# A change to a kernel

A Trainium2 kernel in raw Bass. Each change is traced through the code before it is run; then its result is given, and at the end why.

## The inputs

From the reference program:

~~~python
kernel_name = 'mk_adaln_d2_jaxref_r8_f4f94f'
~~~

The reference program's inputs, by name, type and shape:

~~~text
L0_attn_hidden_states: float32 [8, 512, 128]
L0_attn_Wq: float32 [128, 1024]
L0_attn_Wk: float32 [128, 256]
L0_attn_Wv: float32 [128, 256]
L0_attn_Wo: float32 [1024, 128]
L0_ffn_gate_w: float32 [8, 128]
L0_ffn_w1: float32 [8, 128, 512]
L0_ffn_w2: float32 [8, 512, 128]
L0_c: float32 [8, 128]
L0_wmod: float32 [128, 768]
L1_attn_w_q: float32 [128, 128]
L1_attn_w_k: float32 [128, 128]
L1_attn_w_v: float32 [128, 128]
L1_attn_w_o: float32 [128, 128]
L1_attn_rel_emb: float32 [65, 8]
L1_ffn_W1: float32 [8, 128, 512]
L1_ffn_b1: float32 [8, 512]
L1_ffn_W2: float32 [8, 512, 128]
L1_ffn_b2: float32 [8, 128]
L1_ffn_Wr: float32 [128, 8]
L1_ffn_br: float32 [8]
L1_c: float32 [8, 128]
L1_wmod: float32 [128, 768]
~~~

## The kernel

This version passes the check below. Parts that the changes do not touch are left out, as marked.

~~~python
from contextlib import ExitStack
import concourse.bass as bass
import numpy as np
from concourse import mybir
F32 = mybir.dt.float32
BF16 = mybir.dt.bfloat16
U32 = mybir.dt.uint32
ALU = mybir.AluOpType
ACT = mybir.ActivationFunctionType
AX = mybir.AxisListType
P = 128
B, S, D = 8, 512, 128
NT = S // P
BANK = 512
H0, KV0, HD0 = 16, 4, 64
PAIRS = H0 // 2
H1, HD1 = 16, 8
RMAX = 32
# ... lines 19 to 24 stand in the diff
HALF = 4
EPS = 1e-5
NEG = -1e30
BAND_E0 = P + CH
BAND_W = BAND_E0 + P
KP = KV0 // 2
VW = KV0 * HD0
CW = 3 * P
NU = H0 // GRP * NT
MAX, BV, AUX, CTX = 4, 5, 6, 7
# ... lines 35 to 38 left out
PARTS_K, PARTS_Q = (0, 0, 1, 1, 0, 2), (0, 1, 0, 1, 2, 0)
# ... lines 40 to 42 left out
NG = H1 // GRP
# ... lines 44 to 46 left out
QUAD = 32
QG = P // QUAD
QC = CH // QG
TABLES1 = 2 * S + 4 * D + BAND_W + (NCH + 2) * P + 1 + HD1
FOLDS = QG * QUAD + QC + QC * QC
SLOTS = 256
TILES = 2 * B * S // SLOTS + E - 1
TILES_OF = B * S // SLOTS
# ... lines 55 to 63 left out
        self.engine, self.seen = engine, {}
    def wait_ge(self, sem, value):
        if value > self.seen.get(sem.name, 0):
            self.engine.wait_ge(sem, value)
            self.seen[sem.name] = value
# ... lines 69 to 79 left out
        self.of = of
# ... lines 81 to 95 left out
def rope_tables(seq, dim, pick_even):
    inv = 1.0 / np.float32(10000.0) ** (np.arange(0, dim, 2, dtype=np.float32) / np.float32(dim))
    ang = np.arange(seq, dtype=np.float32)[:, None] * inv.astype(np.float32)[None, :]
    cos, sin = np.cos(ang), np.sin(ang)
    if pick_even:
        cos = np.concatenate([cos, cos], -1)[:, 0::2]
        sin = np.concatenate([sin, sin], -1)[:, 0::2]
    sign = np.where(np.arange(dim) % 2 == 0, 1.0, -1.0)[:, None]
    return np.repeat(cos.T, 2, 0).astype(np.float32), (sign * np.repeat(sin.T, 2, 0)).astype(np.float32)
SWAP = [p ^ 1 for p in range(32)]
def shape_constants():
    c0, s0 = rope_tables(S, HD0, True)
    c1, s1 = rope_tables(S, HD1, False)
    p = np.arange(P)
    out = {
# ... lines 111 to 117 stand in the diff
    fold = np.zeros((P, QG, QUAD), np.float32)
    fold[p, p // QUAD, p % HD1] = 1.0
    out["folds"] = np.concatenate([
        fold.reshape(P, -1), p[:, None] // HD1 % QC == np.arange(QC)[None, :],
        np.tile(np.eye(QC).reshape(1, -1), (P, 1))], 1).astype(np.float32)
    out["before"] = (p[:, None] < p[None, :]).astype(np.float32)
    n = np.arange(NT)
    out["table2"] = np.concatenate([
        np.tile(np.arange(E) * B * S + 1, (P, NT)),
        (np.arange(2)[:, None] * B * S + n[None, :] * P).reshape(1, -1) + p[:, None],
        np.tile(np.arange(TILES_OF) * SLOTS, (P, 1)),
        np.tile(np.arange(TILES), (P, 1))], 1).astype(np.float32)
    empty = np.zeros((SLOTS, ROW), np.uint32)
    empty[:, D] = 2 * B * S
    out["empty"] = empty.view(np.float32)
    keep = np.ones((P, NT * E), np.float32)
# ... lines 134 to 136 left out
def band_index():
    i = np.arange(CH)[:, None]
    e = np.arange(BAND_W)[None, :] - BAND_E0
    return np.clip(e - i, -RMAX, 0) + RMAX
def build(nc, t, out):
    ctx = ExitStack()
    with ctx:
        def sb(name, shape, dt=F32):
            return ctx.enter_context(nc.sbuf_tensor(name, shape, dt))
        def semaphore(name):
            return ctx.enter_context(nc.semaphore(name))
        psum = ctx.enter_context(nc.psum_tensor("psum", [P, 8, BANK], F32))
# ... lines 149 to 153 left out
        ident = sb("ident", [P, P])
        ident_bf = sb("ident_bf", [P, P], BF16)
        neg_ident = sb("neg_ident", [P, P], BF16)
        ones_bf = sb("ones_bf", [P, P], BF16)
        ones_col = sb("ones_col", [P, QUAD])
        folds = sb("folds", [P, FOLDS])
        fold = folds[:, 0:QG * QUAD].rearrange("p (t d) -> p t d", t=QG)
        own_query = folds[:, QG * QUAD:QG * QUAD + QC]
        own_copy = folds[:, QG * QUAD + QC:].rearrange("p (a j) -> p a j", a=QC)
        causal = sb("causal", [P, P], BF16)
        modc = sb("modc", [P, 2, B])
        mod_e = sb("mod_e", [P, 2, B])
# ... lines 166 to 172 stand in the diff
        rope_a = sb("rope_a", [P, 2, S])
        rope_b = sb("rope_b", [P, 2, S])
        raw = sb("raw", [P, 2, S])
        ctx_sum = sb("ctx_sum", [P, 2, 2, BANK])
        gmax = sb("gmax", [P, NT])
# ... lines 178 to 189 left out
        def carve(shape, restart=False):
            if restart:
                Arena.at = 0
            n = int(np.prod(shape))
# ... lines 194 to 227 left out
        y_at = back_at + 10 * BANK + NT * GRP
# ... lines 229 to 234 left out
        Arena.at = tables_at
# ... lines 236 to 241 left out
        scratch = [arena[:, select_at:select_at + SELECT], prob[:, 0, 0:SELECT]]
        prob1, qx = [], prob[:, :, :].rearrange("p z (h s) -> p z h s", h=GRP)
# ... lines 244 to 246 left out
        gm = [a.rearrange("p (c w h j) -> p c w h j", c=NCH, w=2, h=GRP)
              for a in (carve([BANK // 2]), rope_b[:, 1, 0:BANK // 2])]
        Arena.at = back_at
        prob1.append(carve([4, BANK]))
        prob1.append(carve([6, BANK]))
        ctx_recip = carve([NT * GRP])
        assert Arena.at == y_at
        part = place(part_at, [2, 3, S // 2]).bitcast(BF16)
        v_head = place(fetched_at, [2, NT * H1, QUAD])
        assert acc_end <= tables_at - QC * S
        q_copies = arena[:, tables_at - QC * S:tables_at].rearrange("p (a s) -> p a s", a=QC)
        qf = rope_a[:, 1, :]
        ctx_grp = ctx_sum[:, 0, 0, :]
# ... lines 260 to 265 stand in the diff
            small[:, 2 * E + k * NT * E:2 * E + (k + 1) * NT * E].rearrange("p (n e) -> p n e", n=NT)
            for k in range(1, 9))
        rw = [rw0, rw1]
        ngt = small[:, 2 * E + 9 * NT * E:2 * E + 9 * NT * E + NT]
        class Left:
            at = 0
        def leave(shape):
            n = int(np.prod(shape))
# ... lines 274 to 290 left out
        earlier = leave([P // 2]).bitcast(BF16)
# ... lines 292 to 295 left out
        high, low = leave([NT]), leave([NT])
# ... lines 297 to 299 left out
        more = lists[:, 0:E * TILES_OF].rearrange("p (e k) -> p e k", e=E)
# ... lines 301 to 310 left out
        Arena.at = H1 * S + S
        y_sum = carve([2, SLOTS // P, D])
        y_out = carve([SENT, SLOTS // P, D])
        both = carve([B, 2, NT, D])
        parts_dram = nc.dram_tensor("qk_parts", (B, 2, P, 3, S), BF16, kind="Internal").ap()
        q_dram = nc.dram_tensor("q_copies", (B, QUAD, H1, S), F32, kind="Internal").ap()
# ... lines 317 to 323 left out
        def y_of(r):
            g, x = divmod(r, E)
# ... lines 326 to 333 left out
        def scores_of(u):
            i, k0 = u["i"], u["k0"]
            banks = 1 + i // 2
            a = psum[:, k0:k0 + 2 * banks, :].rearrange("p (z k) c -> p z (k c)", z=2)[:, :, 0:(i + 1) * 2 * P]
            return a.rearrange("p z (j c) -> p z j c", c=2 * P)
        def prob_of(u):
            a = prob[:, u["n"] % 2, 0:(u["i"] + 1) * BANK]
# ... lines 341 to 498 left out
        for b in range(B):
# ... lines 500 to 520 left out
            if b == HALF + 1:
                places = [(1, behind), (2, between), (5, behind), (5, behind), (6, between), (7, behind), (9, behind),
                          (9, behind), (10, between), (11, behind)]
                for k, f in enumerate(select(0)):
                    at, where = places[k % len(places)]
# ... lines 526 to 542 left out
        def keys_out(b, at=0):
            add("parts_out", what="key", b=b, at=at)
        def queries_out(b, at=0):
            add("parts_out", what="query", b=b, at=at)
        def copy_out(b, a, at=0):
            add("copy_out", b=b, a=a, at=at)
        def stack(what, b, r, at=0):
            add("stack", what=what, b=b, r=r, at=at)
        def qload(a, q, at=0):
# ... lines 552 to 770 left out
        d_ident, d_c, d_wmod, d_x0, d_x, d_w0, d_wo, d_w1, d_first, d_zero, d_router, d_fill, d_table2 = (
            semaphore(n) for n in ("d_ident", "d_c", "d_wmod", "d_x0", "d_x", "d_w0", "d_wo", "d_w1", "d_first", "d_zero",
                                   "d_router", "d_fill", "d_table2"))
        d_ff0 = [semaphore(f"d_ff0_{x}") for x in range(HALF)]
        d_ff0 += [d_ff0[HALF - 1]] * (E - HALF)
        d_rows = [semaphore(f"d_rows{h}") for h in range(2)]
        d_fetched = [[semaphore(f"d_fetched{f}_{x}") for x in range(E)] for f in range(2)]
        d_added = [semaphore(f"d_added{b}") for b in range(B)]
        d_acc = [semaphore(f"d_acc{z}") for z in range(ABUFS)]
        d_parts = {w: semaphore(f"d_parts_{w}") for w in ("key", "query")}
        d_qf = semaphore("d_qf")
        d_qx = [semaphore(f"d_qx{z}") for z in range(2)]
        d_stack = [{w: semaphore(f"d_stack_{w}{z}") for w in ("key", "query")} for z in range(2)]
        d_out = [semaphore(f"d_out{b}") for b in range(B)]
        d_sent = [semaphore(f"d_sent{z}") for z in range(2)]
        d_pack = [semaphore(f"d_pack{z}") for z in range(PACKS)]
        d_got = [semaphore(f"d_got{z}") for z in range(SENT)]
        d_y = [semaphore(f"d_y{z}") for z in range(SENT)]
        d_both = [semaphore(f"d_both{b}") for b in range(B)]
        tables_ready, row_ready, tiles_ready = (semaphore(n) for n in ("tables_ready", "row_ready", "tiles_ready"))
        turn2_full, got_ready, up2_full, hid2_done, down2_full, y2_drained, y2_ready, out_ready = (
            semaphore(n) for n in ("turn2_full", "got_ready", "up2_full", "hid2_done", "down2_full", "y2_drained",
                                   "y2_ready", "out_ready"))
        meet = semaphore("meet")
        mod_exp, silu_ready, mod_full, mod_ready, consts_ready = (
            semaphore(n) for n in ("mod_exp", "silu_ready", "mod_full", "mod_ready", "consts_ready"))
        aux_full, aux_drained, pool_done, dve_chain = (
# ... lines 798 to 803 stand in the diff
        colmax_ready = {"v": colmax_dve, "a": colmax_act}
        scored1, colmax1_dve, colmax1_act, max_full, max_done, shifted1, prob1_ready = (
            semaphore(n) for n in ("scored1", "colmax1_dve", "colmax1_act", "max_full", "max_done", "shifted1",
                                   "prob1_ready"))
        colmax1_ready = {"v": colmax1_dve, "a": colmax1_act}
        bv_full, bv_done, folded, ctx1_drained = (
            semaphore(n) for n in ("bv_full", "bv_done", "folded", "ctx1_drained"))
        r_shift, r_exp, router_done, e_shift, e_exp, rw_ready = (
            semaphore(n) for n in ("r_shift", "r_exp", "router_done", "e_shift", "e_exp", "rw_ready"))
        rows_full, xin_done, up_full, hid_done, down_full, y_done = (
            semaphore(n) for n in ("rows_full", "xin_done", "up_full", "hid_done", "down_full", "y_done"))
        band_ready, slots_chosen = (semaphore(n) for n in ("band_ready", "slots_chosen"))
# ... lines 816 to 823 left out
        with nc.Block() as block:
            @block.sync
            def _(sp):
                w = Waits(sp)
                sp.dma_start(xn[:, 0:NT, :], x_tok[:, 0:NT, :]).then_inc(d_x0, 16)
                sp.dma_start(ident[:, :], t["ident"]).then_inc(d_ident, 16)
# ... lines 830 to 833 left out
                sp.dma_start(causal_f, t["causal"]).then_inc(d_x, 16)
# ... lines 835 to 838 left out
                for h in range(2):
                    sp.dma_start(added_rows[h].rearrange("(b r) d -> b r d", b=HALF),
                                 t["zeros"].unsqueeze(0).to_broadcast([HALF, S, D])).then_inc(d_zero, 16)
                for e in range(E + 1):
                    sp.dma_start(sent_tiles[e * TILES_OF:(e + 1) * TILES_OF],
                                 t["empty"].unsqueeze(0).to_broadcast([TILES_OF, SLOTS, ROW])).then_inc(d_fill, 16)
                for s in order.steps:
# ... lines 846 to 887 left out
                    elif s.kind == "stack":
                        b, what, r = s["b"], s["what"], s["r"]
                        which, pp, stack = ((0, PARTS_K[r], k_st) if what == "key" else (1, PARTS_Q[r], q_st))
# ... lines 891 to 900 left out
                    elif s.kind == "qload":
# ... lines 902 to 908 left out
                        sp.dma_start(qx[QUAD * q:QUAD * (q + 1), a % 2, :, q * P:(q + 1) * P],
                                     q_dram[b, :, GRP * g:GRP * (g + 1), q * P:(q + 1) * P]).then_inc(d_qx[a % 2], 16)
# ... lines 911 to 946 left out
            def _(pe):
                w = Waits(pe)
                def mm(o, lhsT, rhs, start, stop=True):
                    return pe.matmul(o, lhsT, rhs, start=start, stop=stop, skip_group_check=True)
# ... lines 951 to 966 left out
                def down2(t2):
                    w.wait_ge(y2_drained, t2 - 1)
                    for c in range(FC):
                        w.wait_ge(hid2_done, FC * t2 + c + 1)
                        for h in range(SLOTS // P):
                            ins = mm(psum[:, 5 + 2 * (t2 % 2), h * P:(h + 1) * P], hid1[:, t2 % 2, c, h * P:(h + 1) * P],
# ... lines 973 to 981 left out
                def modulation(rows):
                    for n, (L, j) in enumerate(rows):
                        ins = mm(psum[:, CTX, (L * 6 + j) * B:(L * 6 + j + 1) * B], wmod[:, L, j * D:(j + 1) * D],
                                 modc[:, L, :], start=(L + j == 0))
                    ins.then_inc(mod_full, 1)
                for s in order.steps:
# ... lines 988 to 990 left out
                    elif k == "xload":
# ... lines 992 to 995 left out
                        for n in range(NT):
                            ins = pe.transpose(psum[:, b % 4, n * P:(n + 1) * P], xn[:, b * NT + n, :], ident[:, :])
# ... lines 998 to 1004 left out
                    elif k == "tokens":
# ... lines 1006 to 1009 left out
                        for n in range(NT):
                            ins = pe.transpose(psum[:, AUX, n * P:(n + 1) * P],
                                               xT[:, b * S + n * P:b * S + (n + 1) * P], ident[:, :])
                        ins.then_inc(aux_full, 1)
                    elif k == "norm":
# ... lines 1015 to 1017 left out
                        for n in range(NT):
                            ins = pe.transpose(psum[:, AUX, n * P:(n + 1) * P], tok[:, n, :], ident[:, :])
                        ins.then_inc(aux_full, 1)
                    elif k == "project":
# ... lines 1022 to 1028 left out
                        mm(psum[:, AUX, :], weight, hT[:, b % 2 if L else 0, :], True).then_inc(aux_full, 1)
                    elif k == "value0":
                        w.wait_ge(aux_drained, max(s.aux, drained(normed_h[0, "a", s["b"]])))
                        for n in (2 * s["half"], 2 * s["half"] + 1):
                            ins = mm(psum[:, AUX, (n % 2) * 256:(n % 2 + 1) * 256], hT[:, 0, n * P:(n + 1) * P], wv,
                                     start=(n % 2 == 0))
                        ins.then_inc(aux_full, 1)
                    elif k == "scores":
# ... lines 1037 to 1042 left out
                                                 rotated[0, "key", b, m].pool))
                        for j in range(i + 1):
                            for par in range(2):
                                rows = slice(HD0 * par, HD0 * (par + 1))
                                mm(scores_of(u)[:, par, j, :].rearrange("p (a q) -> p a q", a=2),
# ... lines 1048 to 1056 stand in the diff
                        n = u["n"]
                        by, value = cm_at[n]
                        w.wait_ge(colmax_ready[by], value)
                        w.wait_ge(ctx_drained, n - 2)
                        w.wait_ge(max0_done, n)
                        for h in range(GRP):
                            ins = mm(psum[:, CTX, h * P:(h + 1) * P], colmax[:, n % 2, h * P:(h + 1) * P],
                                     ident_bf[:, :], start=(h == 0))
                        ins.then_inc(max0_full, 1)
                    elif k == "shift":
# ... lines 1067 to 1073 stand in the diff
                                ins = mm(scores_of(u)[:, par, j:j + nj, a * P:(a + 1) * P],
                                         rowmax[:, n % 2, h:h + 1].to_broadcast([P, P]),
                                         neg_ident[:, :].unsqueeze(1).to_broadcast([P, nj, P]), False)
                        ins.then_inc(shifted, 1)
                    elif k == "values":
                        u = s["u"]
                        b, m, i, n = (u[x] for x in ("b", "m", "i", "n"))
                        w.wait_ge(prob_ready, n + 1)
                        w.wait_ge(aux_drained, drained(value_of[b, 1]))
                        w.wait_ge(ctx_drained, n)
                        w.wait_ge(max0_done, min(n + 3, UNITS))
                        for j in range(i + 1):
                            for c in range(3):
                                for h in range(GRP):
                                    d0 = HD0 * (2 * m + h // 2) + QUAD * c
                                    ins = mm(psum[QUAD * h:QUAD * (h + 1), CTX, c * P:(c + 1) * P],
                                             v0[b % 2][:, j, d0:d0 + QUAD] if c < 2 else ones_col[:, :],
                                             prob_of(u)[:, h // 2, j, h % 2 * P:(h % 2 + 1) * P], start=(j + c == 0))
                        ins.then_inc(ctx_full, 1)
                    elif k == "scores1":
                        u = s["u"]
                        b, g, i, h0, nh, n = (u[x] for x in ("b", "g", "i", "h0", "nh", "n"))
                        W = nh * P
# ... lines 1097 to 1101 left out
                        mm(slot(n)[:, i * W:(i + 1) * W], ident_bf[:, :],
                           causal[:, :].unsqueeze(1).to_broadcast([P, nh, P]), True)
                        for j in range(i + 1):
                            for a in range(nh):
                                h = GRP * g + h0 + a
                                mm(slot(n)[:, j * W + a * P:j * W + (a + 1) * P],
# ... lines 1108 to 1110 left out
                        for r in range(4):
                            for q, c, before in band_round(r, i):
                                keys = slice(QUAD * q, QUAD * (q + 1))
                                ins = mm(chunk(slot(n)[keys, (i - before) * W:(i - before + 1) * W], c).rearrange(
# ... lines 1115 to 1119 left out
                    elif k == "maxima1":
# ... lines 1121 to 1126 left out
                        for a in range(u["nh"]):
                            ins = mm(psum[:, MAX, a * P:(a + 1) * P], colmax[:, n % 2, a * P:(a + 1) * P],
                                     ident_bf[:, :], start=(a == 0))
                        ins.then_inc(max_full, 1)
                    elif k == "shift1":
                        u = s["u"]
                        i, nh, n = u["i"], u["nh"], u["n"]
                        W = nh * P
                        w.wait_ge(max_done, n + 1)
                        for j in range(0, i + 1, BANK // W):
                            nj = min(BANK // W, i + 1 - j)
                            for a in range(nh):
                                for q in range(QG):
                                    keys = slice(QUAD * q, QUAD * (q + 1))
                                    ins = mm(slot(n)[keys, j * W:(j + nj) * W].rearrange("p (j c) -> p j c", j=nj)[
                                                 :, :, a * P:(a + 1) * P],
                                             rowmax[:, n % 2, a:a + 1].to_broadcast([P, QUAD]),
                                             neg_ident[:, :].unsqueeze(1).to_broadcast([P, nj, P]), False)
                        ins.then_inc(shifted1, 1)
                    elif k == "bv":
                        G, r, half = s["G"], s["r"], s["half"]
# ... lines 1148 to 1150 left out
                        for c in range(NCH // 2 * half, NCH // 2 * (half + 1)):
                            for before in range(2 if c < 2 else 1):
                                ws = slice(0, 2) if r or not before else slice(1, 2)
                                for q in range(QG):
                                    rows = slice(QUAD * q, QUAD * (q + 1))
# ... lines 1156 to 1194 left out
                    elif k == "sel_load":
                        half = s["half"]
                        rows = HALF * E
                        w.wait_ge(router_done, HALF * (half + 1))
# ... lines 1199 to 1204 left out
                    elif k == "sel_transposed":
                        rows = HALF * E
                        area = scratch[s["half"]]
                        w.wait_ge(slots_chosen, s["half"] + 1)
                        w.wait_ge(aux_drained, s.aux)
                        pe.transpose(psum[:, AUX, 0:rows], area[0:rows, S:S + CAP], ident[0:rows, 0:rows])
                        pe.transpose(psum[:, AUX, rows:2 * rows], area[0:rows, S + 2 * CAP:S + 3 * CAP],
                                     ident[0:rows, 0:rows]).then_inc(aux_full, 1)
# ... lines 1213 to 1276 left out
                    elif k == "finish1":
                        w.wait_ge(aux_drained, max(s.aux, drained(back1_of[s["b"]])))
                        mm(psum[:, AUX, :], wo1, ctx1T, True).then_inc(aux_full, 1)
# ... lines 1280 to 1320 left out
            def _(act):
# ... lines 1322 to 1336 left out
                for s in order.steps:
# ... lines 1338 to 1365 left out
                    elif k == "value0":
                        b, half = s["b"], s["half"]
# ... lines 1368 to 1372 left out
                    elif k == "scores" and s["u"]["i"] == 0:
# ... lines 1374 to 1377 left out
                        act.copy(colmax[:, n % 2, :].rearrange("p (z c) -> p z c", z=2),
                                 scores_of(u)[:, :, 0, :]).then_inc(colmax_act, 1)
# ... lines 1380 to 1387 left out
                    elif k == "scores1" and s["u"]["i"] == 0:
# ... lines 1389 to 1391 left out
                        act.copy(colmax[:, n % 2, :], slot(n)[:, 0:BANK]).then_inc(colmax1_act, 1)
                    elif k == "exp1":
                        u = s["u"]
                        G, i, h0, nh, n = (u[x] for x in ("G", "i", "h0", "nh", "n"))
                        W = nh * P
# ... lines 1397 to 1404 left out
                    elif k == "drain1":
                        G = s["G"]
# ... lines 1407 to 1409 left out
                        act.copy(ctx_grp, psum[:, CTX, :]).then_inc(ctx1_drained, 1)
                    elif k == "values":
# ... lines 1412 to 1416 left out
                        act.copy(ctx_sum[:, 0, n % 2, 0:CW], psum[:, CTX, 0:CW]).then_inc(ctx_drained, 1)
# ... lines 1418 to 1450 left out
                    elif k == "gains":
                        w.wait_ge(aux_full, s.aux + 1)
                        act.copy(gain[:, 4 * s["half"]:4 * s["half"] + 4, :],
# ... lines 1454 to 1470 left out
            def _(dve):
# ... lines 1472 to 1477 left out
                def tile(t2):
# ... lines 1479 to 1483 left out
                    dve.tensor_tensor(y_sum[:, t2 % 2, :, :],
                                      psum[:, 5 + 2 * (t2 % 2), 0:SLOTS].rearrange("p (s d) -> p s d", d=D),
                                      pack[:, t2 % PACKS, 2 * F + FC:PACK].unsqueeze(1).to_broadcast(
# ... lines 1487 to 1489 left out
                    for h in range(SLOTS // P):
                        ins = dve.tensor_scalar(y_out[:, z, h, :], y_sum[:, t2 % 2, h, :], got[:, z, h, D + 1:D + 2],
                                                None, ALU.mult)
                    ins.then_inc(y2_ready, 1)
                def tile_list(n, rows, taken, last):
                    no = tile_no[:, 0:n]
                    chain.mark(dve.tensor_tensor(more, rows.unsqueeze(2).to_broadcast([1, E, TILES_OF]),
                                                 full_tiles.unsqueeze(1).to_broadcast([1, E, TILES_OF]), ALU.is_gt))
                    chain.wait()
                    chain.mark(dve.tensor_reduce(tiles_of, more, AX.X, ALU.add))
                    chain.mark(dve.memset(passed[:, 0, :], 1.0))
                    chain.wait()
                    if last:
                        chain.mark(dve.tensor_tensor(tiles_of, tiles_of, used[:, 0:E], ALU.subtract))
                        chain.wait()
                    chain.mark(dve.tensor_tensor_scan(tiles_to, passed[:, 0, :], tiles_of, 0.0, ALU.mult, ALU.add))
                    chain.mark(dve.tensor_copy(weight, tiles_of))
                    chain.wait()
                    if last:
                        chain.mark(dve.tensor_tensor(weight, weight, used[:, 0:E], ALU.add))
                        chain.wait()
                        chain.mark(dve.tensor_tensor(weight, weight, used[:, 1:E + 1], ALU.subtract))
                    chain.mark(dve.tensor_tensor(
                        passed[:, 0:n, :], no.unsqueeze(2).to_broadcast([1, n, E]),
                        tiles_to.unsqueeze(1).to_broadcast([1, n, E]), ALU.is_ge))
                    chain.wait()
                    chain.mark(dve.tensor_reduce(tile_expert[:, 0:n], passed[:, 0:n, :], AX.X, ALU.add))
                    chain.wait()
                    chain.mark(dve.tensor_tensor(passed[:, 0:n, :], passed[:, 0:n, :],
                                                 weight.unsqueeze(1).to_broadcast([1, n, E]), ALU.mult))
                    chain.mark(dve.tensor_copy(expert_no[:, taken:taken + n], tile_expert[:, 0:n]))
                    chain.wait()
                    chain.mark(dve.tensor_reduce(tile_first[:, 0:n], passed[:, 0:n, :], AX.X, ALU.add))
                    chain.mark(dve.scalar_tensor_tensor(tile_unit[:, 0:n], tile_expert[:, 0:n], float(TILES_OF), no,
                                                        ALU.mult, ALU.add))
                    chain.wait()
                    if last:
                        chain.mark(dve.tensor_scalar(tile_unit[:, 0:n], tile_unit[:, 0:n], used[:, 0:1], None, ALU.add))
# ... lines 1528 to 1533 stand in the diff
                    k = s.kind
                    if k == "barrier":
                        meet_all(dve, s)
                    elif k == "silu":
                        w.wait_ge(mod_exp, 1)
                        chain.mark(dve.tensor_scalar(mod_e[:, :, :], mod_e[:, :, :], 1.0, None, ALU.add))
                        chain.wait()
                        chain.mark(dve.reciprocal(mod_e[:, :, :], mod_e[:, :, :]))
                        chain.wait()
                        dve.tensor_tensor(modc[:, :, :], modc[:, :, :], mod_e[:, :, :], ALU.mult).then_inc(silu_ready, 1)
# ... lines 1544 to 1549 stand in the diff
                        dve.tensor_copy(mod[:, 0, SH_A, :], psum[:, CTX, 0:n])
                        dve.tensor_scalar(mod[:, 0, SC_A, :], psum[:, CTX, n:n + B], 1.0, None, ALU.add).then_inc(
                            mod_ready, 1)
                    elif k == "mod_signs":
                        n = GA_A * B
                        w.wait_ge(mod_full, 2)
                        chain.mark(dve.tensor_copy(mod[:, :, :, :].rearrange("p a b c -> p (a b c)")[:, n:],
                                                   psum[:, CTX, n:12 * B]))
# ... lines 1558 to 1560 left out
                        for n, j in enumerate((GA_A, GA_B)):
                            g, sgn, mag = mod[:, :, j, :], modg[:, :, n, 0, :], modg[:, :, n, 1, :]
                            chain.mark(dve.tensor_scalar(sgn, g, 0.0, 2.0, ALU.is_ge, ALU.mult))
                            chain.wait()
                            dve.tensor_scalar(sgn, sgn, -1.0, None, ALU.add)
                            chain.mark(dve.tensor_scalar(mag, g, -1.0, None, ALU.mult))
                            chain.wait()
                            chain.mark(dve.tensor_tensor(mag, mag, g, ALU.max))
                            chain.wait()
                            chain.mark(dve.tensor_scalar(mag, mag, 0.25, None, ALU.max))
                            chain.wait()
# ... lines 1572 to 1578 stand in the diff
                        if L == 0 and which == "a":
                            w.wait_ge(d_x if b else d_x0, XREST if b else 16)
                        else:
                            w.wait_ge(aux_drained, drained(tokened[L, which, b]))
                        for n in range(NT):
# ... lines 1584 to 1589 left out
                    elif k == "center":
# ... lines 1591 to 1595 left out
                        for n in range(NT):
                            ins = dve.tensor_scalar(tok[:, n, :], tok[:, n, :], moments[:, n, 0:1], rstd[:, n:n + 1],
                                                    ALU.subtract, ALU.mult)
                        ins.then_inc(normed, 1)
                    elif k == "project" and not s["L"] and s["b"] == 0:
# ... lines 1601 to 1605 left out
                        dve.tensor_tensor(rope_a[:, z, :], raw[:, z, :], rope0[:, 0, :], ALU.mult).then_inc(rot_a, 1)
# ... lines 1607 to 1617 left out
                    elif k == "scores":
                        u = s["u"]
                        i, n = u["i"], u["n"]
                        if i:
                            w.wait_ge(max0_full, n - 1)
                            w.wait_ge(scored, n + 1)
                            dve.tensor_reduce(colmax[:, n % 2, :].rearrange("p (z c) -> p z c", z=2),
                                              scores_of(u).rearrange("p z j c -> p z c j"),
                                              AX.X, ALU.max).then_inc(colmax_dve, 1)
                    elif k == "maxima":
# ... lines 1628 to 1635 stand in the diff
                        dve.reciprocal(ctx_sum[:, 0, n % 2, 2 * P:CW], ctx_sum[:, 0, n % 2, 2 * P:CW]).then_inc(recip, 1)
                    elif k == "out_proj":
                        b, i = s["b"], s["i"]
                        cols = slice(b * S + i * P, b * S + (i + 1) * P)
                        w.wait_ge(aux_full, s.aux + 1)
                        dve.scalar_tensor_tensor(xT[:, cols], psum[:, AUX, 0:P], mod[:, 0, GA_A, b:b + 1], xT[:, cols],
                                                 ALU.mult, ALU.add).then_inc(aux_drained, 1)
                    elif k == "router0":
                        b = s["b"]
                        w.wait_ge(aux_drained, drained(s))
                        chain.mark(dve.tensor_reduce(gmax[:, :], gexp[:, :, :], AX.X, ALU.max))
                        chain.wait()
                        dve.tensor_tensor(gexp[:, :, :], gexp[:, :, :], gmax[:, :].unsqueeze(2).to_broadcast([P, NT, E]),
                                          ALU.subtract).then_inc(r_shift, 1)
                        w.wait_ge(r_exp, b + 1)
                        chain.mark(dve.tensor_reduce(gsum[:, :], gexp[:, :, :], AX.X, ALU.add))
# ... lines 1652 to 1654 left out
                        dve.tensor_tensor(prob_tok[:, :, b, :], gexp[:, :, :],
                                          gsum[:, :].unsqueeze(2).to_broadcast([P, NT, E]),
                                          ALU.mult).then_inc(router_done, 1)
                    elif k.startswith("sel_"):
                        half = s["half"]
                        rows = HALF * E
                        area = scratch[half][0:rows]
                        work, gates, token_f = area[:, 0:S], area[:, S:S + CAP], area[:, S + 2 * CAP:S + 3 * CAP]
                        token = area[:, S + CAP:S + 2 * CAP].bitcast(U32)
                        if k == "sel_load":
                            if half:
                                w.wait_ge(ctx_full, UNITS)
                            w.wait_ge(aux_full, s.aux + 1)
                            dve.tensor_copy(work, psum[0:rows, AUX, :]).then_inc(aux_drained, 1)
                            w.wait_ge(aux_drained, drained(s))
                        elif k == "sel_eight":
                            eight = slice(8 * s["r"], 8 * s["r"] + 8)
# ... lines 1672 to 1677 left out
                        else:
# ... lines 1679 to 1683 left out
                            dve.tensor_copy(slot_token[:, half * rows:(half + 1) * rows], psum[:, AUX, rows:2 * rows])
                            dve.tensor_copy(slot_gate[:, half * HALF:(half + 1) * HALF, :].rearrange("p b e -> p (b e)"),
                                            psum[:, AUX, 0:rows]).then_inc(aux_drained, 1)
                    elif k == "x1":
                        b = s["b"]
                        cols = slice(b * S, (b + 1) * S)
                        w.wait_ge(aux_full, s.aux + 1)
                        dve.scalar_tensor_tensor(xT[:, cols], psum[:, AUX, :], mod[:, 0, GA_B, b:b + 1], xT[:, cols],
                                                 ALU.mult, ALU.add).then_inc(aux_drained, 1)
                    elif k == "down0":
                        r = s["r"]
                        g, x = divmod(r, E)
# ... lines 1696 to 1700 left out
                        dve.tensor_tensor(y_of(r).rearrange("p (b d) -> p b d", b=TWO),
                                          psum[:, 4 + r % 2, 0:TWO * D].rearrange("p (b d) -> p b d", b=TWO),
                                          slot_gate[:, g * TWO:(g + 1) * TWO, x].unsqueeze(2).to_broadcast(
                                              [P, TWO, D]), ALU.mult).then_inc(y_done, 1)
                    elif k == "first_place":
# ... lines 1706 to 1708 left out
                        dve.tensor_scalar(band, band, rel0_col[:, 0:1], None, ALU.subtract).then_inc(band_ready, 1)
# ... lines 1710 to 1726 left out
                    elif k == "scores1" and s["u"]["i"]:
                        u = s["u"]
                        i, n = u["i"], u["n"]
                        W = u["nh"] * P
                        w.wait_ge(max_full, n - 1)
                        w.wait_ge(scored1, n + 1)
                        dve.tensor_reduce(colmax[:, n % 2, 0:W],
                                          slot(n)[:, 0:(i + 1) * W].rearrange("p (j c) -> p c j", c=W),
                                          AX.X, ALU.max).then_inc(colmax1_dve, 1)
                    elif k == "maxima1":
# ... lines 1737 to 1740 left out
                        dve.tensor_reduce(rowmax[:, n % 2, 0:nh],
                                          psum[:, MAX, 0:nh * P].rearrange("p (h k) -> p h k", k=P),
                                          AX.X, ALU.max).then_inc(max_done, 1)
                    elif k == "own":
# ... lines 1745 to 1747 left out
                        dve.tensor_tensor(gm[s["r"]].rearrange("p c w h j -> p (c w h) j"),
                                          band_values.rearrange("p c w h j -> p (c w h) j"),
                                          own_query.unsqueeze(1).to_broadcast([P, BANK // 2 // QC, QC]),
                                          ALU.mult).then_inc(bv_done, 1)
                    elif k == "turn":
# ... lines 1753 to 1757 left out
                        dve.tensor_tensor(ctx_tok[:, :, GRP * g:GRP * (g + 1), :],
                                          psum[:, AUX, :].rearrange("p (n h c) -> p n h c", n=NT, h=GRP)[:, :, :, 0:HD1],
                                          ctx_recip.rearrange("p (n h) -> p n h", n=NT).unsqueeze(3).to_broadcast(
                                              [P, NT, GRP, HD1]), ALU.mult).then_inc(aux_drained, 1)
                    elif k == "finish1":
# ... lines 1763 to 1765 left out
                        dve.scalar_tensor_tensor(xT[:, cols], psum[:, AUX, :], mod[:, 1, GA_A, b:b + 1], xT[:, cols],
                                                 ALU.mult, ALU.add).then_inc(aux_drained, 1)
                    elif k == "router1":
                        w.wait_ge(d_router, 48)
                        w.wait_ge(aux_full, s.aux + 1)
                        dve.tensor_tensor(sc, psum[:, AUX, 0:NT * E].rearrange("p (n e) -> p n e", n=NT),
                                          br_row.unsqueeze(1).to_broadcast([P, NT, E]), ALU.add).then_inc(aux_drained, 1)
# ... lines 1773 to 1787 left out
                    elif k == "chosen1":
# ... lines 1789 to 1794 left out
                        dve.tensor_tensor(ex, sc, top[:, :, 0:1].to_broadcast([P, NT, E]), ALU.subtract).then_inc(
                            e_shift, 1)
                    elif k == "weights1":
# ... lines 1798 to 1809 left out
                        dve.tensor_tensor(rw[b % 2], ex, ngt.unsqueeze(2).to_broadcast([P, NT, E]), ALU.mult).then_inc(
# ... lines 1811 to 2020 left out
def kernel(**inputs):
# ... lines 2022 to 2024 left out
    rows = np.arange(H0 * HD0).reshape(KP, 2, 2, 2, 2, QUAD)
# ... lines 2026 to 2051 left out
~~~

## The check

Each version is built for the chip and then run in the instruction-level simulator with its race detector on. The run must end, and the outputs must be finite and agree with the reference within bounds. A version can fail by a data race, a semaphore race, a deadlock, NaN or inf, wrong values, a read of memory that it has not written, or a refusal by the build. The simulator fills memory that was never written with NaN and refuses most reads of bytes that still belong to an earlier tile. The race detector takes semaphore waits and drains, with what follows from them, as order. Queue order serves between TensorE's matmuls and transposes, except in the row-tile case below; on another engine it does not order a compute instruction's write after an earlier compute instruction's read, whatever the distance. It also counts as data races, when nothing orders them, two engines on one PSUM bank and 32-partition quadrant, reads included; two matmuls from different row tiles of one tiling mode into one bank and quadrant; and two Pool instructions in which different Q7 cores both read or both write the same 16 partitions, the cores being counted from each operand's start partition. A wait on an engine's compute instruction covers its earlier compute instructions. Most reads of SBUF or PSUM bytes last written under another tensor's name are refused, padding included.

## Change 1, to the kernel above

~~~diff
--- before.py
+++ after.py
@@ -19,6 +19,7 @@
 CH = 16
 NCH = P // CH
 GRP = 4
+HQ = P // 2
 E, F = 8, 512
 FC = F // P
 CAP = 2 * S // E
@@ -111,7 +112,8 @@
         "rope0": np.stack([np.tile(c0, (P // HD0, 1)), np.tile(s0, (P // HD0, 1))], 1),
         "rope1": np.stack([np.tile(c1, (P // HD1, 1)), np.tile(s1, (P // HD1, 1))], 1),
         "ident": np.eye(P, dtype=np.float32),
-        "causal": np.where(p[:, None] <= p[None, :], 0.0, NEG).astype(np.float32),
+        "causal": np.stack([np.where(p[:, None] <= p[None, :], 0.0, NEG),
+                            np.where(p[:, None] >= p[None, :], 0.0, -NEG)], 1).astype(np.float32),
         "first_token": (np.arange(HALF * E)[:, None] // E * S).astype(np.float32),
         "zeros": np.zeros((S, D), np.float32),
     }
@@ -166,7 +168,7 @@
         mod = sb("mod", [P, 2, 6, B])
         modg = sb("modg", [P, 2, 2, 2, B])
         prob = sb("prob", [P, 2, 4 * BANK])
-        causal_f = prob[:, 0, 0:P]
+        causal_f = prob[:, 0, 0:2 * P].rearrange("p (a c) -> p a c", a=2)
         colmax = sb("colmax", [P, 2, BANK], BF16)
         rowmax = sb("rowmax", [P, 2, GRP], BF16)
         hT = sb("hT", [P, 2, S])
@@ -260,6 +262,9 @@
         ctx_tok = ctx_sum[:, 1, 0, :].rearrange("p (n h d) -> p n h d", n=NT, h=H1)
         rest = ctx_sum[:, 0, 1, :]
         xn1 = ctx_sum[:, 1, 1, :].rearrange("p (n d) -> p n d", n=NT)
+        spread = ctx_sum[:, 1, 0, :].bitcast(BF16)[:, 0:2 * GRP * HQ].rearrange("p (z h q) -> p z h q", z=2, h=GRP)
+        neg_half = ctx_sum[:, 1, 1, 0:HQ // 2].bitcast(BF16)
+        later_keys = ctx_sum[:, 1, 1, HQ // 2:HQ // 2 + P // 2].bitcast(BF16)
         small = raw[:, 1, :]
         wr, br_row, keep = small[:, 0:E], small[:, E:2 * E], small[:, 2 * E:2 * E + NT * E]
         sc, gt, eq1, cum1, ex, rw0, rw1, top = (
@@ -798,6 +803,7 @@
             semaphore(n) for n in ("aux_full", "aux_drained", "pool_done", "dve_chain"))
         x_full, x_loaded, moments_ready, normed, rot_a, swapped, key_rest = (
             semaphore(n) for n in ("x_full", "x_loaded", "moments_ready", "normed", "rot_a", "swapped", "key_rest"))
+        rowmax_made = semaphore("rowmax_made")
         scored, colmax_dve, colmax_act, max0_full, max0_done, shifted, prob_ready, ctx_full, ctx_drained, recip = (
             semaphore(n) for n in ("scored", "colmax_dve", "colmax_act", "max0_full", "max0_done", "shifted",
                                    "prob_ready", "ctx_full", "ctx_drained", "recip"))
@@ -1048,9 +1054,11 @@
                                    kT[z][rows, m, j * P:(j + 1) * P], qT[z][rows, 2 * q:2 * q + 2, i * P:(i + 1) * P],
                                    start=(j % 2 == 0))
                         w.wait_ge(consts_ready, 1)
-                        for par in range(2):
-                            ins = mm(scores_of(u)[:, par, i, :], ident_bf[:, :],
-                                     causal[:, :].unsqueeze(1).to_broadcast([P, 2, P]), False)
+                        for half, par in ((0, 0), (1, 1), (1, 0), (0, 1)):
+                            rows = slice(HQ * half, HQ * (half + 1))
+                            ins = mm(scores_of(u)[:, par, i, :].rearrange("p (a q) -> p a q", a=2)[:, :, rows],
+                                     later_keys[rows, :],
+                                     neg_half[rows, :].unsqueeze(1).to_broadcast([HQ, 2, HQ]), False)
                         ins.then_inc(scored, 1)
                     elif k == "maxima":
                         u = s["u"]
@@ -1067,7 +1075,18 @@
                         u = s["u"]
                         i, n = u["i"], u["n"]
                         w.wait_ge(max0_done, n + 1)
-                        for h in range(GRP):
+                        for swapped_banks in range(2 if i >= 2 else 0):
+                            for j in range(0, i + 1, 2):
+                                nj = min(2, i + 1 - j)
+                                for half in range(2):
+                                    par = half ^ swapped_banks
+                                    rows = slice(HQ * half, HQ * (half + 1))
+                                    ins = mm(scores_of(u)[:, par, j:j + nj, :].rearrange(
+                                                 "p j (a q) -> p a j q", a=2)[:, :, :, rows],
+                                             ones_bf[rows, :],
+                                             spread[rows, n % 2, 2 * par:2 * par + 2, :].unsqueeze(2).to_broadcast(
+                                                 [HQ, 2, nj, HQ]), False)
+                        for h in range(GRP if i < 2 else 0):
                             par, a = divmod(h, 2)
                             for j in range(0, i + 1, 2):
                                 nj = min(2, i + 1 - j)
@@ -1528,6 +1547,7 @@
                         chain.wait()
                     dve.tensor_tensor(unit_no[:, taken:taken + n], tile_unit[:, 0:n], tile_first[:, 0:n],
                                       ALU.subtract).then_inc(tiles_ready, 1)
+                spreads = 0
                 dve.memset(ones_bf[:, :], 1.0)
                 dve.memset(ones_col[:, :], 1.0)
                 for s in order.steps:
@@ -1544,6 +1564,7 @@
                         w.wait_ge(d_ident, 16)
                         dve.tensor_copy(ident_bf[:, :], ident[:, :])
                         dve.tensor_scalar(neg_ident[:, :], ident[:, :], -1.0, None, ALU.mult)
+                        dve.scalar_tensor_tensor(neg_half, ident[:, 0:HQ], -1.0, ident[:, HQ:P], ALU.mult, ALU.subtract)
                     elif k == "mod_first":
                         n = SC_A * B
                         w.wait_ge(mod_full, 1)
@@ -1572,7 +1593,8 @@
                             ins = dve.tensor_tensor(g, sgn, mag, ALU.mult)
                         ins.then_inc(mod_ready, 1)
                         w.wait_ge(d_x, XREST)
-                        dve.tensor_copy(causal[:, :], causal_f).then_inc(consts_ready, 1)
+                        dve.tensor_copy(causal[:, :], causal_f[:, 0, :])
+                        dve.tensor_copy(later_keys, causal_f[:, 1, :]).then_inc(consts_ready, 1)
                     elif k == "stat":
                         L, which, b = s["L"], s["which"], s["b"]
                         tok, _, _, _ = tokens_of(L, which, b)
@@ -1628,8 +1650,16 @@
                         n = s["u"]["n"]
                         w.wait_ge(max0_full, n + 1)
                         w.wait_ge(shifted, n - 1)
-                        dve.tensor_reduce(rowmax[:, n % 2, :], psum[:, CTX, :].rearrange("p (h k) -> p h k", h=GRP),
-                                          AX.X, ALU.max).then_inc(max0_done, 1)
+                        ins = dve.tensor_reduce(rowmax[:, n % 2, :], psum[:, CTX, :].rearrange("p (h k) -> p h k", h=GRP),
+                                                AX.X, ALU.max)
+                        if s["u"]["i"] >= 2:
+                            ins.then_inc(rowmax_made, 1)
+                            spreads += 1
+                            w.wait_ge(rowmax_made, spreads)
+                            ins = dve.tensor_tensor(
+                                spread[:, n % 2, :, :], rowmax[:, n % 2, :].unsqueeze(2).to_broadcast([P, GRP, HQ]),
+                                neg_half.unsqueeze(1).to_broadcast([P, GRP, HQ]), ALU.mult)
+                        ins.then_inc(max0_done, 1)
                     elif k == "late":
                         n = s["u"]["n"]
                         w.wait_ge(ctx_drained, n + 1)
~~~

### Trace

1. The hunks, in order.
- `HQ = P // 2` = 64.
- "causal" becomes [128, 2, 128]; plane 1 is 0 where p >= col and +1e30 elsewhere.
- `causal_f` widens to `prob[:, 0, 0:256]`.
- New bf16 views of `ctx_sum`: `spread` in `[:, 1, 0, :]`, `neg_half` and `later_keys` in `[:, 1, 1, :]`.
- New semaphore `rowmax_made`.
- PE "scores": two full-height mask matmuls become four 64-row matmuls into `scores_of(u)[:, par, i, :]`.
- PE "shift": for i >= 2, 64-row matmuls from `ones_bf` and `spread`; the old loop only for i < 2.
- DVE: counter `spreads`.
- DVE: `neg_half` written from `ident`.
- DVE: `later_keys` copied; `consts_ready` moves to that copy.
- DVE "maxima": for i >= 2, `spread` written after `rowmax`; `max0_done` moves to that write.

2. Banks. In `scores_of`, `banks = 1 + i // 2`, and plane par spans banks k0 + par·banks onward; block j takes 256 columns, so it lies in bank k0 + par·banks + j // 2. For i = 0 or 1: par 0 in k0, par 1 in k0+1. For i = 2 or 3: par 0 in k0, k0+1; par 1 in k0+2, k0+3.

3. Row tiles. The Trainium skill, "TensorE: Matmul & The Clock Gate", states that the row tile follows the start partition of `lhsT` and `rhs`. With `rows = slice(HQ * half, HQ * (half + 1))`, half 0 is the tile at row 0 and half 1 the tile at row 64, both 64 rows by 128 columns. Outputs cover all 128 partitions, so all four quadrants of a bank. The existing score matmuls use `rows = slice(HD0 * par, HD0 * (par + 1))`: tile par writes only plane par's banks, so each bank has one row tile. The old mask and shift matmuls were 128 rows high, another tiling mode.

4. Mask matmuls by hand, first unit with i = 0, no `wait_ge` inside the loop:
- score, par 0: tile 0, bank k0; score, par 1: tile 64, bank k0+1.
- `w.wait_ge(consts_ready, 1)`: a DVE semaphore, and `Waits` drops it after the first time.
- (0, 0): tile 0, bank k0, columns 0:64 and 128:192.
- (1, 1): tile 64, bank k0+1, columns 64:128 and 192:256.
- (1, 0): tile 64, bank k0, columns 64:128 and 192:256.
- (0, 1): tile 0, bank k0+1, columns 0:64 and 128:192.

Does anything order (1, 0) after (0, 0), both into bank k0? Only (1, 1) stands between them. `then_inc(scored, 1)` sits on the fourth matmul, and PE waits on none of its own semaphores and issues no drain in the block. The check accepts queue order between TensorE instructions except across row tiles, and counts two row tiles of one mode on one bank and quadrant as a race. The Trainium skill, "PSUM — Partial Sum Buffer", says that different row tiles cannot access one bank at once, that software must synchronise them, and that guarding goes by bank and quadrant, not by address, so disjoint columns do not help. The pair is unordered: a data race. The same holds for (0, 1) against (1, 1) in k0+1. For i = 3 the pairs fall in k0+1 and k0+3, so every unit repeats it.

5. Shift matmuls, i = 2. The wait `max0_done >= n + 1` follows from `max0_full`, a PE increment later than the score matmuls, so those are complete. Inside, swapped_banks 0: j = 0 gives tile 0 in k0, tile 64 in k0+2; j = 2 gives tile 0 in k0+1, tile 64 in k0+3. swapped_banks 1: j = 0 gives tile 0 in k0+2, tile 64 in k0. Bank k0 receives both tiles with three or four matmuls between and no wait. Distance is not order under the check, so a second race of the same kind stands here, later than step 4.

6. Values of the mask. `neg_half[p, c] = -ident[p, c] - ident[p, 64 + c]`, so -1 at c = p mod 64. The product gives out[k, 64·half + c] = -later_keys[64·half + c, k]: 0 where query >= key, else -1e30. The old form added causal[k, q], 0 where k <= q. These agree. For the shift, out[k, c] = sum over rows of `spread[r, h, c]` = -rowmax[64·half + c, h], with h = 2·par + a as in `divmod(h, 2)`; multiplying bf16 by -1 is exact. Shapes: the output is [128, a=2, nj, 64] and the operand [64, 2, nj, 64], at most 256 columns within one bank since j steps by 2. All use `start` False on columns the score matmuls wrote, so they accumulate.

7. Operands. The `scalar_tensor_tensor` reads two SBUF inputs both starting at partition 0; the `spread` multiply likewise. Both write bf16 to SBUF at 4-byte offsets. `spread` needs 2·4·64 = 512 bf16 of the 1024 in its plane; `neg_half` takes floats 0:32, `later_keys` floats 32:96: disjoint. No new tensor is allocated. The three-dim free patterns on the matmul resemble the `[P, nj, P]` broadcast with one more dim; the Trainium skill does not say whether the builder limits this.

8. Writers before readers. `neg_half` and `later_keys` are written on DVE under the name `ctx_sum`. PE waits `consts_ready >= 1`, carried by the `later_keys` copy, which covers earlier DVE instructions; the step order in `order.steps` is left out, but `ident_bf`, written beside `neg_half`, fed the matmuls behind that same wait. `causal_f` arrives by one DMA on `d_x`, still 16, so `w.wait_ge(d_x, XREST)` holds its count. DVE's own read of `neg_half` comes after `rowmax_made`, a wait on a later DVE instruction.

9. `rowmax_made`. First unit with i >= 2: increment to 1, `spreads` = 1, wait >= 1; each later one adds one to both. `max0_done` still rises once per unit. Reuse of `spread[:, n % 2]`: the readers are unit n-2's shift matmuls, and `w.wait_ge(shifted, n - 1)` is met by unit n-2's increment, which closes it.

10. Aliases. `ctx_tok` and `xn1` share the new views' bytes; layer 0's drain writes `ctx_sum[:, 0, n % 2, 0:CW]` only. The lines placing the first writes of `ctx_tok` and `xn1` are left out.

11. Weighing. Values, counts and operands close. The row-tile conflict in step 4 follows from the printed loop on every schedule and in the first "scores" unit; the shift conflict of step 5 comes after it. A refusal over access-pattern depth is not shown by the lines. The forecast is a data race in PSUM bank k0 between mask matmuls (0, 0) and (1, 0).

Verdict before the run: it fails with a data race (chance of passing: 14 in 100).

### Result

The version failed with a data race.

~~~text
PsumBankConflict: PSUM bank conflict (core 0): PE WRITE(psum) and the earlier PE WRITE(psum) both use PSUM bank 1, partitions 0-31, and nothing orders them: the earlier instruction is PE instruction #64 and engine PE is only synchronized with PE instructions through #55. PSUM collision: two Tensor Engine matmuls from different row tiles (stationary operands at SBUF partitions 0 and 64, tiling mode 64x128) write the same PSUM bank quadrant (partitions 0-127 and 0-127) without ordering. The PE array runs different row tiles of one tiling mode concurrently; on trn2 this is NRT error 1004 (PSUM_COLLISION) at 4 or more fp32 columns per matmul and silently wrong sums at 1-2 columns.
Prior Instruction I-1900 :  PE Matmult wait:S[consts_ready]>=1 out=[dt.float32@psum_set+768:[[4096, 128], [128, 2], [1, 64]]] in=[dt.bfloat16@ctx_sum_set+3072:[[4096, 64], [0, 2], [1, 64]], dt.bfloat16@ctx_sum_set+3136:[[4096, 64], [1, 128]]] start_tensor_calc=False stop_tensor_calc=True tile_size=(64, 128) tile_position=(0, 0) 
Current Instruction I-1902 :  PE Matmult out=[dt.float32@psum_set+832:[[4096, 128], [128, 2], [1, 64]]] in=[dt.bfloat16@ctx_sum_set+265216:[[4096, 64], [0, 2], [1, 64]], dt.bfloat16@ctx_sum_set+265280:[[4096, 64], [1, 128]]] start_tensor_calc=False stop_tensor_calc=True tile_size=(64, 128) tile_position=(64, 0) 
~~~

## Trying a fix

Step 4 found this. I-1900 is mask matmul (0, 0) at `tile_position=(0, 0)`, I-1902 is (1, 0) at (64, 0). Offsets 768 and 832 lie 64 columns apart in bank 1. Step 5's shift passes share the slip; both need a completion wait between passes.

~~~diff
--- before.py
+++ after.py
@@ -805,4 +805,5 @@
             semaphore(n) for n in ("x_full", "x_loaded", "moments_ready", "normed", "rot_a", "swapped", "key_rest"))
         rowmax_made = semaphore("rowmax_made")
+        tiles_swapped = semaphore("tiles_swapped")
         scored, colmax_dve, colmax_act, max0_full, max0_done, shifted, prob_ready, ctx_full, ctx_drained, recip = (
             semaphore(n) for n in ("scored", "colmax_dve", "colmax_act", "max0_full", "max0_done", "shifted",
@@ -953,4 +954,5 @@
             def _(pe):
                 w = Waits(pe)
+                tile_swaps = 0
                 def mm(o, lhsT, rhs, start, stop=True):
                     return pe.matmul(o, lhsT, rhs, start=start, stop=stop, skip_group_check=True)
@@ -1056,4 +1058,8 @@
                         w.wait_ge(consts_ready, 1)
                         for half, par in ((0, 0), (1, 1), (1, 0), (0, 1)):
+                            if (half, par) == (1, 0):
+                                tile_swaps += 1
+                                ins.then_inc(tiles_swapped, 1)
+                                w.wait_ge(tiles_swapped, tile_swaps)
                             rows = slice(HQ * half, HQ * (half + 1))
                             ins = mm(scores_of(u)[:, par, i, :].rearrange("p (a q) -> p a q", a=2)[:, :, rows],
@@ -1077,4 +1083,8 @@
                         w.wait_ge(max0_done, n + 1)
                         for swapped_banks in range(2 if i >= 2 else 0):
+                            if swapped_banks:
+                                tile_swaps += 1
+                                ins.then_inc(tiles_swapped, 1)
+                                w.wait_ge(tiles_swapped, tile_swaps)
                             for j in range(0, i + 1, 2):
                                 nj = min(2, i + 1 - j)
~~~

Each wait covers the first pass and all earlier score matmuls before the row tiles exchange banks. The counter rises with each increment in program order on PE, so every wait is met by an instruction already issued. Between units, the existing waits through `max0_done` and `shifted` order the tiles. The remaining risk is a hidden fault: `spread`, `neg_half` or `later_keys` sharing `ctx_sum` bytes with left-out users, or the wider `causal_f`. Chance of passing: 82 in 100.

The patched version passed the check.

The pass confirms both waits together, and the outputs agree. The mask wait and the shift wait were not run apart, and the patched version was not run on a chip. The patch cures the fault: the 64-row matmuls stay, but the two passes of each block no longer overlap. "Between units, the existing waits" rests partly on left-out lines, such as those ahead of the score matmuls; the run found no fault there.

## Why change 1 failed

The Trainium skill, "PSUM — Partial Sum Buffer", gives the rule, and the check applies it: different row tiles of one tiling mode may not write one bank and quadrant unless software orders them. Before the change the mask and shift matmuls used all 128 rows, another mode, and the score matmuls tied `rows` to `par`.

The fault would likely show on a chip: that page reports error 1004 for such writes from 4 fp32 columns up, and these have 128.

The trace in hindsight. Step 4 decided it.

Step 4's "first unit with i = 0" was a guess about left-out lines. The first write reported starts at column 256 of bank 1, which is an odd block (1 or 3), so the unit has i = 1 with k0 = 1, or i = 3 with k0 = 0; in the second case the bank is k0 + 1, not the k0 of step 11. That write carries the `consts_ready` wait, which `Waits` issues once, so this is the first "scores" unit.

Step 5: "three or four matmuls between" is loose. For bank k0 the order is k0, k0+2, k0+1, k0+3, k0+2, k0: four between. Bank k0+2 has two between. No run reported this second race; the patched version orders it as well.

The build accepted the three-dim matmul patterns, which settles step 7's doubt. The patched version ran to the end with outputs that agree, which bears out step 6's values; steps 8 and 10 rested on left-out lines, and no fault showed there.

To carry over. When a full-height matmul is split into row tiles, of 64 rows or fewer, list the row tile and the PSUM bank of each new matmul, and check that each bank and quadrant gets one row tile of any one tiling mode or that PE waits on a completion, or drains, between them. Alternating banks and disjoint columns give no order.
